# A change to a kernel

A Trainium2 kernel in raw Bass for eight cores. Each change is traced through the code before it is run; then its result is given, and at the end why.

## The inputs

From the reference program:

~~~python
kernel_name = 'mk_conv_seq_d2_conv_nchw64_778ff8'
_drawn_inputs = setup_inputs
def setup_inputs(seed: int = 0):
    np.random.seed(seed)
    _w = jnp.asarray
    def _rec_inputs():
        import jax
        import jax.numpy as jnp
        _gk = jax.random.key(seed)
        x = -0.0009438 + 1 * jax.random.normal(jax.random.fold_in(_gk, 1), (2, 64, 96, 96), jnp.float32)
        return x
    x = _rec_inputs()
    def _L0_conv_setup():
        import jax, jax.numpy as jnp
        import numpy as np
        B, C, IC, H, W = (2, 64, 32, 96, 96)
        key = jax.random.key(seed)
        ks = jax.random.split(key, 8)
        s_in = 1.0 / np.sqrt(C)
        s_ic = 1.0 / np.sqrt(IC)
        return {'x': jax.random.normal(ks[0], (B, C, H, W), dtype=jnp.float32), 'Wg': jax.random.uniform(ks[1], (IC, C), jnp.float32, -s_in, s_in), 'bg': jax.random.uniform(ks[2], (IC,), jnp.float32, -s_in, s_in), 'Wt': jax.random.uniform(ks[3], (IC, C), jnp.float32, -s_in, s_in), 'bt': jax.random.uniform(ks[4], (IC,), jnp.float32, -s_in, s_in), 'Wp': jax.random.uniform(ks[5], (IC, C), jnp.float32, -s_in, s_in), 'bp': jax.random.uniform(ks[6], (IC,), jnp.float32, -s_in, s_in), 'Wo': jax.random.uniform(ks[7], (C, IC), jnp.float32, -s_ic, s_ic), 'bo': jax.random.uniform(jax.random.fold_in(key, 9), (C,), jnp.float32, -s_ic, s_ic)}
    _L0_conv_all = _L0_conv_setup()
    _L0_conv_in = {k: v for k, v in _L0_conv_all.items() if k in ('Wg', 'bg', 'Wt', 'bt', 'Wp', 'bp', 'Wo', 'bo', )}
    del _L0_conv_all
    def _L1_conv_setup():
        import jax, jax.numpy as jnp
        import numpy as np
        key = jax.random.key(seed)
        ks = jax.random.split(key, 7)
        B, C, H, W = (4, 64, 64, 64)
        C8 = C // 8
        return {'x': jax.random.normal(ks[0], (B, C, H, W), dtype=jnp.float32), 'Wq': jax.random.normal(ks[1], (C8, C), dtype=jnp.float32) * 0.05, 'bq': jax.random.normal(ks[2], (C8,), dtype=jnp.float32) * 0.05, 'Wk': jax.random.normal(ks[3], (C8, C), dtype=jnp.float32) * 0.05, 'bk': jax.random.normal(ks[4], (C8,), dtype=jnp.float32) * 0.05, 'Wv': jax.random.normal(ks[5], (C, C), dtype=jnp.float32) * 0.05, 'bv': jax.random.normal(ks[6], (C,), dtype=jnp.float32) * 0.05}
    _L1_conv_all = _L1_conv_setup()
    _L1_conv_in = {k: v for k, v in _L1_conv_all.items() if k in ('Wq', 'bq', 'Wk', 'bk', 'Wv', 'bv', )}
    del _L1_conv_all
    return {
        "x": x,
        "L0_conv_Wg": _L0_conv_in["Wg"],
        "L0_conv_bg": _L0_conv_in["bg"],
        "L0_conv_Wt": _L0_conv_in["Wt"],
        "L0_conv_bt": _L0_conv_in["bt"],
        "L0_conv_Wp": _L0_conv_in["Wp"],
        "L0_conv_bp": _L0_conv_in["bp"],
        "L0_conv_Wo": _L0_conv_in["Wo"],
        "L0_conv_bo": _L0_conv_in["bo"],
        "L1_conv_Wq": _L1_conv_in["Wq"],
        "L1_conv_bq": _L1_conv_in["bq"],
        "L1_conv_Wk": _L1_conv_in["Wk"],
        "L1_conv_bk": _L1_conv_in["bk"],
        "L1_conv_Wv": _L1_conv_in["Wv"],
        "L1_conv_bv": _L1_conv_in["bv"],
    }
def setup_inputs(seed=0):
    import zlib
    import numpy as np
    out = dict(_drawn_inputs(seed))
    spreads = {}
    factors = {'L0_conv_bt': 4.802, 'L0_conv_bp': 8.0, 'L1_conv_bq': 8.0, 'L1_conv_bk': 8.0}
    for name, (base, spread) in spreads.items():
        noise = np.random.default_rng([zlib.crc32(name.encode()), seed]).standard_normal(out[name].shape)
        drawn = base * np.exp(spread * noise) if base else spread * noise
        out[name] = jnp.asarray(drawn.astype(out[name].dtype))
    for name, factor in factors.items():
        out[name] = (out[name] * factor).astype(out[name].dtype)
    return out
~~~

## The kernel

This version passes the check below. Parts that the changes do not touch are left out, as marked.

~~~python
from contextlib import ExitStack
import concourse.bass as bass
from concourse import mybir
F32 = mybir.dt.float32
F32R = mybir.dt.float32r
ALU = mybir.AluOpType
ACT = mybir.ActivationFunctionType
AX = mybir.AxisListType
CORES = 8
C = 64
D = 32
DQ = 8
BANK = 512
K = 128
P3 = 3 * D
W_BT, W_BP = 0, 1
W_T = 2
W_P = W_T + 2 * P3
W_FIRST = W_P + 2 * P3
W_QK = W_FIRST
W_G = W_QK + 4 * D
W_V = W_G + 2 * D
W_O = W_V + 2 * C
W_BG = W_O + 4 * C
W_BV = W_BG + D
W_BQK = W_BV + C
W_BO, W_LOW, W_BLOW = W_BQK + 1, W_BQK + 2, W_BQK + 3
W_COLS = W_BQK + 4
def attention_kernel(nc, x, wpack, out):
    H = x.shape[1]
    N = 2 * H
    OWN = out.shape[1]
    T = N // 128
    TH = T // 2
    CH = H // BANK
    assert H % BANK == 0 and N % 128 == 0
    PARTS = CH
    PW = H // PARTS
    AU = -(-H // (2 * BANK))
    AW = [H // (4 * AU) * 2 + 2 * (u < H % (4 * AU) // 4) for u in range(AU)]
    A_AT = [2 * sum(AW[:u]) for u in range(AU)]
    A_UNITS = T * AU
    A_LEAD = 3
    RAW = 4
    assert 2 * sum(AW) == H and max(AW) <= BANK
    UW = 3 * BANK
    THIRDS = N // (2 * UW)
    QW = UW // 4
    QZ = BANK - QW
    ZE = 4
    P_SLOTS = 4
    TT = T // THIRDS
    B_UNITS = THIRDS * T * 2
    assert THIRDS * 2 * UW == N
    X1 = H // QW
    X_SETS = X1 // 4
    X_SET = H // X_SETS
    VT = 4
    V_JOBS = TH // VT
    CHANGE = [("qk", 0), ("qk", 1), ("qk", 2), ("v", 0), *[("x1", k) for k in range(4, 8)], ("qk", 3), ("v", 1),
              ("x1", 8), ("x1", 9), ("qk", 4), ("x1", 10), ("qk", 5), ("x1", 11), ("qk", 6), ("qk", 7), ("v", 2),
              ("qk", 8), ("qk", 9), ("scores", 0), ("qk", 10), ("qk", 11)]
    QK_BANKS = 3
    V_EARLY = sum(name == "v" for name, _ in CHANGE)
    V_AFTER = {j: V_EARLY + j - 1 for j in range(1, 1 + V_JOBS - V_EARLY)}
    assert X1 == 12 and V_JOBS % V_EARLY == 0
    BLOCKS = N // BANK
    OWN_BLOCKS = OWN // BANK
    EXTRA = OWN - OWN_BLOCKS * BANK
# ... lines 70 to 73 left out
    CHUNKS = [first_a[:2], first_b[:2], [first_a[2], first_b[2]]] + [others[k:k + 2] for k in range(0, len(others), 2)]
    NJ = len(CHUNKS)
    OWN_CHUNKS = 3
    JW = 2 * BANK
    P_RING, X_RING = 3, 2
    GROUP = 4
    KEPT = 2 * GROUP
    PIECES = [(k, c) for k in range(OWN_BLOCKS) for c in range(2)]
    FILL_AT = ((1, 5), (1, 8), (2, 1), (2, 3))
    PW1 = BANK // 2
    FLUSH_AT = 7
    BUFFERS = 3
    SLOTS = []
# ... lines 87 to 94 left out
    with ctx:
        def sb(name, shape, dt=F32, stack=ctx):
            return stack.enter_context(nc.sbuf_tensor(name, shape, dt))
        def sem(name):
            return ctx.enter_context(nc.semaphore(name))
# ... lines 100 to 103 left out
        warm = sb("warm", [128, 128])
        warm_exp = sb("warm_exp", [128, 1])
        x_sb = sb("x_sb", [128, H])
        th = sb("th", [K, N], F32R)
        psd = sb("psd", [K, N], F32R)
        with ExitStack() as l0:
            ph = sb("ph", [K, N], F32R, l0)
            gT = sb("gT", [128, T * D], F32, l0)
            part = sb("part", [128, T, AU], F32, l0)
            negmax = sb("negmax", [128, T], F32, l0)
            nmh = sb("nmh", [128, T], F32R, l0)
            nml = sb("nml", [128, T], F32, l0)
            nmT = sb("nmT", [TT, THIRDS, 2, 128], F32R, l0)
            with ExitStack() as pass_a:
                absd = sb("absd", [128, AU, 2, BANK], F32, pass_a)
                raw = sb("raw", [P3, RAW, BANK], F32, pass_a)
            with ExitStack() as pass_b:
                p0 = sb("p0", [128, P_SLOTS, UW], F32, pass_b)
                psum_p = sb("psum_p", [128, 2, 2, 4, QW], F32, pass_b)
                z_sb = sb("z_sb", [128, 2, QW], F32, pass_b)
                yn = sb("yn", [128, 2 * THIRDS, QW], F32, pass_b)
        with ExitStack() as l1:
            qk_hi = sb("qk_hi", [128, QK_BANKS, QW], F32R, l1)
            qk = sb("qk", [128, H], F32R, l1)
            vT = sb("vT", [128, T * C], F32, l1)
            p1 = sb("p1", [128, P_RING, 2, JW], F32, l1)
            p1_third = sb("p1_third", [128, X_RING, JW], F32, l1)
            p1_extra = sb("p1_extra", [128, KEPT, 2, EXTRA], F32, l1)
            vw = sb("vw", [128, KEPT, OWN_CHUNKS, C], F32, l1)
            stat = sb("stat", [128, 2, 4 * NJ + 3], F32, l1)
        ps = ctx.enter_context(nc.psum_tensor("ps", [128, 8, BANK], F32))
        warm_zero = sem("warm_zero")
        w_in, w_rest_in = sem("w_in"), sem("w_rest_in")
        x_in = [sem(f"x_in{k}") for k in range(PARTS)]
        id_zero, ident_done, ones_done, w_half_done = sem("id_zero"), sem("ident_done"), sem("ones_done"), sem("w_half_done")
        ones_rows = sem("ones_rows")
        proj_mm, proj_hi, proj_lo = sem("proj_mm"), sem("proj_hi"), sem("proj_lo")
        d_mm, d_read, s_mm, s_max = sem("d_mm"), sem("d_read"), sem("s_mm"), sem("s_max")
        late_hi, late_lo, g_done = sem("late_hi"), sem("late_lo"), sem("g_done")
        nm_done, nm_hi, nm_lo, nm_t, nm_copied = (sem(n) for n in ("nm_done", "nm_hi", "nm_lo", "nm_t", "nm_copied"))
        nm_in = [sem(f"nm_in{k}") for k in range(THIRDS)]
        st_mm, p_exp, p_summed, p_used = sem("st_mm"), sem("p_exp"), sem("p_summed"), sem("p_used")
        y_copied, z_mm, z_copied, z_inv, y_done = (sem(n) for n in ("y_copied", "z_mm", "z_copied", "z_inv", "y_done"))
        wo_mm, x1_done = sem("wo_mm"), sem("x1_done")
        q_zero, qk_mm, qk_hi_done, qk_done, k_in = (sem(n) for n in ("q_zero", "qk_mm", "qk_hi_done", "qk_done", "k_in"))
        q_in = [sem(f"q_in{k}") for k in range(X_SETS)]
        v_mm, v_out, v_done, last_vw_done = (sem(n) for n in ("v_mm", "v_out", "v_done", "last_vw_done"))
        t_mm, t_max, t_exp = sem("t_mm"), sem("t_max"), sem("t_exp")
        m_min, m_exp, m_sum, m_inv, vw_done = (sem(n) for n in ("m_min", "m_exp", "m_sum", "m_inv", "vw_done"))
        extra_kept, fill_mm, flush_mm, flush_added, own_added = (sem(n) for n in ("extra_kept", "fill_mm", "flush_mm", "flush_added", "own_added"))
        result_out = sem("result_out")
        FIRST_CHUNKS = 2
        FIRST_TILES = FIRST_CHUNKS * BANK // 128
        jobs = [("sum", 0), ("diff", 0), ("theta", 0), ("sum", 1), ("diff", 1), ("theta", 1)]
        def job_bank(k):
            return (2, 3, 6, 0, 1, 4)[k]
        GT = 3
        BLOCK_UNITS = BANK // 128 * AU
        AT_UNIT = {}
        psi = [(name, c) for c in range(FIRST_CHUNKS, CH) for name in ("psum", "pdiff")]
        for k, item in enumerate(psi[1:]):
            AT_UNIT[max(k, 2 * k - 2)] = item
        for k in range(2, BLOCKS):
            AT_UNIT[BLOCK_UNITS * (k - 2) + (13 if k > 2 else 24)] = ("theta", k)
        for k in range(BLOCKS):
            AT_UNIT[BLOCK_UNITS * k + 3 if k > 1 else 27 + 3 * k] = ("phi", k)
        for k in range(THIRDS - 1):
            AT_UNIT[AU * TT * (k + 1) + 18] = ("maxima", k)
        free = [BLOCK_UNITS * k + 18 for k in range(BLOCKS) if BLOCK_UNITS * k + 18 not in AT_UNIT]
        for k in range(TH // GT):
            AT_UNIT[free[k]] = ("g", GT * k)
        A_ORDER = [psi[0], ("diff", 0)]
        issued, since = 1, BANK
        for g in range(A_UNITS):
            since = 0 if g in AT_UNIT else since + 1
            lead = min(A_LEAD - 1 if since < 3 else A_LEAD, 1 + g // 2)
            ahead = range(issued, min(g + lead + 1, A_UNITS))
            issued += len(ahead)
            A_ORDER += [("sum", g)] + ([AT_UNIT[g]] if since == 0 else []) + [("diff", k) for k in ahead]
        RING = [item for item in A_ORDER if item[0] != "sum"]
        LATE = [item for item in RING if item[0] in ("theta", "phi", "psum", "pdiff")]
        def a_unit(g):
            return (g % FIRST_TILES, g // FIRST_TILES) if g < FIRST_TILES * AU else divmod(g, AU)
        def psd_items(u):
            last = -(-(A_AT[u] + 2 * AW[u]) // BANK) - 1
            return LATE.index(("pdiff", last)) + 1 if last >= FIRST_CHUNKS else 0
        stacks = {"theta": (th, W_T, 1, W_BT), "phi": (ph, W_P, 2, W_BP)}
        def ring_banks(d):
            return ps[:, 4 * (d % 2) + 2:4 * (d % 2) + 4, :]
        def stack_weights(name, k):
            half = k // CH
            return w[:, stacks[name][1] + half * P3:stacks[name][1] + (half + 1) * P3]
        def block_of_x(k):
            return x_sb[:, k % CH * BANK:(k % CH + 1) * BANK]
        def split_target(name, c):
            if name in ("sum", "diff", "psum", "pdiff"):
                at = int(name in ("diff", "pdiff")) * H + c * BANK
                return psd[0:P3, at:at + BANK], 2, W_BP if name in ("sum", "psum") else None
            dst, _, lo, bias = stacks[name]
            return dst[0:P3, c * BANK:(c + 1) * BANK], lo, bias
        def by_array(g):
            return g % (2 * T) // 2 % ZE == ZE - 1
        def unit(g):
            return ps[:, 3 * (g % 2):3 * (g % 2) + 3, :]
        def v_bank(k):
            return ps[:, 7 if k <= V_EARLY else 6 + (k - V_EARLY - 1) % 2, :]
        def buffer(r):
            return ps[:, 2 * (r % BUFFERS):2 * (r % BUFFERS) + 2, :]
        def count(r, kind):
            return sum(s[0] == kind for s in SLOTS[:r + 1])
        NM, SS, EE, ES, MIN, SUM, INV = 0, NJ, 2 * NJ, 3 * NJ, 4 * NJ, 4 * NJ + 1, 4 * NJ + 2
        block = ctx.enter_context(nc.Block())
        @block.sync
        def _(sp):
            sp.dma_start(w[:, 0:W_FIRST], wpack[:, 0:W_FIRST]).then_inc(w_in, 16)
            for k in range(PARTS):
                sp.dma_start(x_sb[:, k * PW:(k + 1) * PW], x[:, k * PW:(k + 1) * PW]).then_inc(x_in[k], 16)
            sp.dma_start(w[:, W_FIRST:W_COLS], wpack[:, W_FIRST:W_COLS]).then_inc(w_rest_in, 16)
            for third in range(THIRDS):
                if third < THIRDS - 1:
                    sp.wait_ge(d_read, RING.index(("maxima", third)) + 1)
                else:
                    sp.wait_ge(nm_copied, 1)
                for k in range(2):
                    sp.dma_start(th[P3 + k:P3 + k + 1, third * TT * 128:(third + 1) * TT * 128].bitcast(F32)
                                 .rearrange("a (t n) -> a t n", n=128),
                                 nmT[:, third, k, :].bitcast(F32)).then_inc(nm_in[third], 16)
            def move(dst, group, at, end):
                h = group % 2
                return sp.dma_start(dst[0:D, h * H + at:h * H + end].bitcast(F32),
                                    qk[D * group:D * group + D, at:end].bitcast(F32))
            sp.wait_ge(s_max, A_UNITS)
            for r in range(D, P3, D):
                sp.dma_start(psd[r:r + D, :].bitcast(F32).rearrange("p (a n) -> p a n", n=128),
                             warm[0:D, :].unsqueeze(1).broadcast_to((D, N // 128, 128))).then_inc(q_zero, 16)
            for k in range(X_SETS):
                sp.wait_ge(qk_done, 4 * (k + 1))
                move(psd, 0, k * X_SET, (k + 1) * X_SET).then_inc(q_in[k], 16)
                move(psd, 1, k * X_SET, (k + 1) * X_SET).then_inc(q_in[k], 16)
                if k == 0:
                    move(th, 2, 0, X_SET).then_inc(q_in[k], 16)
            move(th, 2, X_SET, H).then_inc(k_in, 16)
            move(th, 3, 0, H).then_inc(k_in, 16)
            parts = [(k * BANK, (k + 1) * BANK, own_added, k + 1) for k in range(OWN_BLOCKS)]
            parts += [(OWN_BLOCKS * BANK, OWN, flush_added, T // GROUP)]
            for at, end, done, n in parts:
                sp.wait_ge(done, n)
                sp.dma_start(out[:, at:end], x_sb[:, at:end]).then_inc(result_out, 16)
            sp.wait_ge(result_out, 16 * len(parts))
        @block.tensor
        def _(pe):
            pe.wait_ge(warm_zero, 1)
            for _ in range(12):
                nc.tensor.matmul(ps[:, 7, 0:128], warm[:, :], warm[:, :], start=True, stop=True)
            pe.wait_ge(w_in, 16)
            pe.wait_ge(w_half_done, 4)
            for k, (name, c) in enumerate(jobs):
                if name == "sum":
                    pe.wait_ge(x_in[c], 16)
                lhs = w_half[:, int(name == "diff"), :] if name in ("sum", "diff") else stack_weights(name, c)
                nc.tensor.matmul(ps[0:P3, job_bank(k), :], lhs, block_of_x(c), start=True, stop=True).then_inc(proj_mm, 1)
            def half_unit(k, g, banks):
                t, u = a_unit(g)
                for c in range(2):
                    col = A_AT[u] + c * AW[u]
                    mm = nc.tensor.matmul(banks[:, c, 0:AW[u]], th[0:P3, t * 128:(t + 1) * 128],
                                          psd[0:P3, k * H + col:k * H + col + AW[u]], start=True, stop=True)
                return mm
            for n, (name, k) in enumerate(A_ORDER):
                if name == "sum":
                    if k == 1:
                        pe.wait_ge(proj_lo, len(jobs))
                    if k >= 2:
                        pe.wait_ge(s_max, k - 1)
                    half_unit(0, k, ps[:, 4 * (k % 2):4 * (k % 2) + 2, :]).then_inc(s_mm, 1)
                    continue
                d = RING.index((name, k))
                if d >= 2:
                    pe.wait_ge(d_read, d - 1)
                banks = ring_banks(d)
                if name == "diff":
                    if k % BLOCK_UNITS == 0 and k >= 2 * BLOCK_UNITS:
                        pe.wait_ge(late_lo, LATE.index(("theta", k // BLOCK_UNITS)) + 1)
                    if k == 0:
                        pe.wait_ge(proj_lo, len(jobs) - 1)
                    elif k < FIRST_TILES * AU and k % FIRST_TILES == 0:
                        pe.wait_ge(late_lo, psd_items(k // FIRST_TILES))
                    mm = half_unit(1, k, banks)
                elif name == "maxima":
                    pe.wait_ge(ident_done, 1)
                    pe.wait_ge(nm_lo, k + 1)
                    nc.tensor.transpose(banks[0:TT, 0, 0:128], nmh[:, k * TT:(k + 1) * TT].bitcast(F32), ident[:, :])
                    mm = nc.tensor.transpose(banks[0:TT, 0, 128:256], nml[:, k * TT:(k + 1) * TT], ident[:, :])
                elif name == "g":
                    pe.wait_ge(w_rest_in, 16)
                    for t in range(GT):
                        mm = nc.tensor.matmul(banks[:, 0, t * 2 * D:(t + 1) * 2 * D],
                                              x_sb[:, (k + t) * 128:(k + t + 1) * 128], w[:, W_G:W_G + 2 * D],
                                              start=True, stop=True)
                else:
                    if d == 0:
                        pe.wait_ge(proj_lo, 2)
                    if name == "psum":
                        pe.wait_ge(x_in[k], 16)
                    lhs = w_half[:, int(name == "pdiff"), :] if name in ("psum", "pdiff") else stack_weights(name, k)
                    mm = nc.tensor.matmul(banks[0:P3, 0, :], lhs, block_of_x(k), start=True, stop=True)
                mm.then_inc(d_mm, 1)
            pe.wait_ge(s_max, A_UNITS)
            pe.wait_ge(d_read, len(RING))
            pe.wait_ge(late_lo, len(LATE))
            pe.wait_ge(ones_rows, 1)
            pe.wait_ge(ones_done, 1)
            pe.wait_ge(g_done, 1)
            def scores0(g):
                third, i = divmod(g, 2 * T)
                t, h = divmod(i, 2)
                if i == 0:
                    pe.wait_ge(nm_in[third], 32)
                for c in range(3):
                    at = (third * 2 + h) * UW + c * BANK
                    mm = nc.tensor.matmul(unit(g)[:, c, :], ph[0:P3 + 2, t * 128:(t + 1) * 128],
                                          th[0:P3 + 2, at:at + BANK],
                                          start=True, stop=True)
                mm.then_inc(st_mm, 1)
            def products0(g):
                i = g % (2 * T)
# ... lines 330 to 334 left out
                if by_array(g):
                    for q in range(4):
                        mm = nc.tensor.matmul(ps[D * q:D * q + D, 6 + g % 2, QW:BANK], ones[:, :],
                                              p0[:, g % P_SLOTS, (q + 1) * QW - QZ:(q + 1) * QW],
                                              start=False, stop=False, skip_group_check=True)
                mm.then_inc(p_used, 1)
            def column_sums(third):
                pe.wait_ge(p_summed, (third + 1) * 2 * T)
# ... lines 343 to 348 left out
                for u in range(2):
                    for q in range(4):
                        mm = nc.tensor.matmul(ps[D * q:D * q + D, 6 + u, 0:QW - QZ], ones[:, :],
                                              psum_p[:, third % 2, u, q, 0:QW - QZ],
                                              start=True, stop=True, skip_group_check=True)
                mm.then_inc(z_mm, 1)
            def project_out(k):
                if k >= 4:
                    pe.wait_ge(x1_done, k - 3)
                pe.wait_ge(y_done, 2 * THIRDS - 2 + k // 4)
                for h in range(2):
                    mm = nc.tensor.matmul(ps[C * h:C * h + C, k % 4, 0:QW],
                                          w[:, W_O + C * (k % 4):W_O + C * (k % 4 + 1)],
                                          yn[:, THIRDS * h + k // 4, :], start=True, stop=True)
                mm.then_inc(wo_mm, 1)
# ... lines 364 to 384 left out
            def project_qk(k):
                if k >= QK_BANKS:
                    pe.wait_ge(qk_done, k - QK_BANKS + 1)
                pe.wait_ge(x1_done, k + 1)
                nc.tensor.matmul(ps[:, 4 + k % QK_BANKS, 0:QW], w[:, W_QK:W_QK + 4 * D],
                                 x_sb[:, k * QW:(k + 1) * QW], start=True, stop=True).then_inc(qk_mm, 1)
            def project_v(k):
                if k == V_EARLY + 1:
                    pe.wait_ge(qk_done, X1)
                elif k:
                    pe.wait_ge(v_out, k if k <= V_EARLY else k - 1)
                pe.wait_ge(x1_done, -(-(k + 1) * VT * 128 // QW))
                for t in range(VT):
                    mm = nc.tensor.matmul(v_bank(k)[:, t * 2 * C:(t + 1) * 2 * C],
                                          x_sb[:, (k * VT + t) * 128:(k * VT + t + 1) * 128],
                                          w[:, W_V:W_V + 2 * C], start=True, stop=True)
                mm.then_inc(v_mm, 1)
            for k in range(1, 4):
                project_out(k)
            column_sums(THIRDS - 1)
            def scores1(r):
                _, t, j = SLOTS[r]
                if t == 0 and j in (0, 3, 6):
                    pe.wait_ge(q_in[j // 3], 16 * (3 if j == 0 else 2))
                if t == 0 and j == 0:
                    pe.wait_ge(q_zero, 32)
                for c in range(2):
                    at = CHUNKS[j][c] * BANK
                    mm = nc.tensor.matmul(buffer(r)[:, c, :], th[0:P3, t * 128:(t + 1) * 128], psd[0:P3, at:at + BANK],
                                          start=True, stop=True)
                mm.then_inc(t_mm, 1)
            for name, k in CHANGE:
                if name == "x1":
                    project_out(k)
                elif name == "qk":
                    if k == 2:
                        pe.wait_ge(z_copied, THIRDS)
                    project_qk(k)
                elif name == "v":
# ... lines 424 to 426 left out
            def fill(t, piece):
                k, c = PIECES[piece]
                if piece == 0:
                    pe.wait_ge(*((vw_done, t + 1) if t < T - 1 else (last_vw_done, 1)))
                for h in range(2):
                    mm = nc.tensor.matmul(ps[C * h:C * h + C, 6 + k, c * PW1:(c + 1) * PW1], vw[:, t % KEPT, h, :],
                                          p1[:, t % P_RING, h, k * BANK + c * PW1:k * BANK + (c + 1) * PW1],
                                          start=(t == 0 and c == 0), stop=(t == T - 1), skip_group_check=True)
                mm.then_inc(fill_mm, 1)
            for r, (kind, t, j) in enumerate(SLOTS):
                if r >= BUFFERS:
# ... lines 438 to 441 left out
                if kind == "flush":
# ... lines 443 to 447 left out
                    for n in range(GROUP):
# ... lines 449 to 452 left out
                        for h in range(2):
                            mm = nc.tensor.matmul(buffer(r)[C * h:C * h + C, 0, 0:EXTRA], vw[:, at, 2, :],
                                                  p1_extra[:, at, h, :], start=(n == 0), stop=(n == GROUP - 1))
                    mm.then_inc(flush_mm, 1)
                    continue
                if t == 0 and j == 2:
# ... lines 459 to 470 left out
        def _(act):
            act.wait_ge(warm_zero, 1)
            nc.scalar.activation(warm_exp[:, :], warm[:, 0:1], ACT.Exp)
            act.wait_ge(w_in, 16)
            for k, (name, c) in enumerate(jobs):
                dst, _, bias = split_target(name, c)
                act.wait_ge(proj_mm, k + 1)
                if bias is None:
                    ins = nc.scalar.activation(dst, ps[0:P3, job_bank(k), :], ACT.Copy)
                else:
                    ins = nc.scalar.activation(dst, ps[0:P3, job_bank(k), :], ACT.Identity, bias=w[0:P3, bias:bias + 1])
                ins.then_inc(proj_hi, 1)
            def maxima_out(k, bank):
                return nc.scalar.activation(nmT[:, k], bank[0:TT, 0:256].rearrange("p (r n) -> p r n", r=2), ACT.Copy)
            for d, (name, k) in enumerate(RING):
                act.wait_ge(d_mm, d + 1)
                banks = ring_banks(d)
                if name == "diff":
                    u = a_unit(k)[1]
                    if k >= AU:
                        act.wait_ge(s_max, k - AU + 1)
                    nc.scalar.activation(absd[:, k % AU, :, 0:AW[u]], banks[:, :, 0:AW[u]], ACT.Abs).then_inc(d_read, 1)
                elif name == "maxima":
                    maxima_out(k, banks[:, 0, :]).then_inc(d_read, 1)
                elif name == "g":
                    nc.scalar.activation(
                        gT[:, :].rearrange("p (h t d) -> p h t d", h=2, d=D)[:, :, k:k + GT, :],
                        banks[:, 0, 0:2 * GT * D].rearrange("p (t h d) -> p h t d", h=2, d=D), ACT.Copy)\
                        .then_inc(d_read, 1)
                else:
                    n = LATE.index((name, k))
                    _, _, bias = split_target(name, k)
                    if n >= RAW:
                        act.wait_ge(late_lo, n - RAW + 1)
                    if bias is None:
                        ins = nc.scalar.activation(raw[:, n % RAW, :], banks[0:P3, 0, :], ACT.Copy)
                    else:
                        ins = nc.scalar.activation(raw[:, n % RAW, :], banks[0:P3, 0, :], ACT.Identity,
                                                   bias=w[0:P3, bias:bias + 1])
                    ins.then_inc(d_read, 1)
            def products_out(third):
                act.wait_ge(p_used, (third + 1) * 2 * T)
                nc.scalar.activation(yn[:, third * 2:third * 2 + 2, :], ps[:, 6:8, 0:QW], ACT.Copy).then_inc(y_copied, 1)
            def sums_out(third):
                act.wait_ge(z_mm, third + 1)
                if third:
                    act.wait_ge(y_done, 2 * third)
                nc.scalar.activation(z_sb[:, :, 0:QW - QZ], ps[:, 6:8, 0:QW - QZ], ACT.Copy)
                nc.scalar.activation(z_sb[:, :, QW - QZ:QW], ps[:, 6:8, QW:BANK], ACT.Copy).then_inc(z_copied, 1)
            for g in range(B_UNITS):
                third, i = divmod(g, 2 * T)
                if g == 2:
                    act.wait_ge(nm_t, 1)
                    maxima_out(THIRDS - 1, ps[:, 6, :]).then_inc(nm_copied, 1)
                if third and i == 2:
                    products_out(third - 1)
                if third and i == 3:
                    sums_out(third - 1)
                act.wait_ge(st_mm, g + 1)
                if g >= P_SLOTS:
                    act.wait_ge(p_used, g - P_SLOTS + 1)
                    act.wait_ge(p_summed, g - P_SLOTS + 1)
                nc.scalar.activation(p0[:, g % P_SLOTS, :], unit(g).rearrange("p a n -> p (a n)"), ACT.Exp)\
                    .then_inc(p_exp, 1)
            products_out(THIRDS - 1)
            sums_out(THIRDS - 1)
            def qk_high(k):
                act.wait_ge(qk_mm, k + 1)
                if k >= QK_BANKS:
                    act.wait_ge(qk_done, k - QK_BANKS + 1)
                nc.scalar.activation(qk_hi[:, k % QK_BANKS, :], ps[:, 4 + k % QK_BANKS, 0:QW], ACT.Identity,
                                     bias=w[:, W_BLOW:W_BLOW + 1], scale=w[:, W_LOW:W_LOW + 1]).then_inc(qk_hi_done, 1)
            def v_copy(k):
                act.wait_ge(v_mm, k + 1)
                nc.scalar.activation(vT[:, :].rearrange("p (h t d) -> p h t d", h=2, d=C)[:, :, k * VT:(k + 1) * VT, :],
                                     v_bank(k).rearrange("p (t h d) -> p h t d", h=2, d=C), ACT.Copy).then_inc(v_out, 1)
            for name, k in CHANGE:
                if name == "qk":
# ... lines 549 to 551 left out
            def factors(t):
                st = stat[:, t % 2, :]
                act.wait_ge(m_min, t + 1)
                if t >= 2:
                    act.wait_ge(vw_done, t - 1)
                nc.scalar.activation(st[:, EE:EE + NJ], st[:, NM:NM + NJ], ACT.Exp,
                                     bias=st[:, MIN:MIN + 1], scale=-1.0).then_inc(m_exp, 1)
# ... lines 559 to 584 left out
        def _(dve):
# ... lines 586 to 604 left out
            def maxima(k):
                cols = slice(k * TT, (k + 1) * TT)
                dve.wait_ge(s_max, AU * TT * (k + 1))
                nc.vector.tensor_reduce(negmax[:, cols], part[:, cols, :], AX.X, ALU.max, negate=True).then_inc(nm_done, 1)
                dve.wait_ge(nm_done, k + 1)
                nc.vector.tensor_copy(nmh[:, cols], negmax[:, cols]).then_inc(nm_hi, 1)
                dve.wait_ge(nm_hi, k + 1)
                nc.vector.tensor_tensor(nml[:, cols], negmax[:, cols], nmh[:, cols].bitcast(F32), ALU.subtract)\
                    .then_inc(nm_lo, 1)
# ... lines 614 to 624 left out
            def normalise(third, u):
                n = 2 * third + u + 1
                dve.wait_ge(z_copied, third + 1)
                dve.wait_ge(y_copied, third + 1)
                nc.vector.reciprocal(z_sb[:, u, :], z_sb[:, u, :]).then_inc(z_inv, 1)
                dve.wait_ge(z_inv, n)
                y = yn[:, third * 2 + u, :]
                nc.vector.tensor_tensor(y, y, z_sb[:, u, :], ALU.mult).then_inc(y_done, 1)
# ... lines 633 to 647 left out
            def add_x(k):
                dve.wait_ge(wo_mm, k + 1)
                xs = x_sb[:, k * QW:(k + 1) * QW]
                nc.vector.scalar_tensor_tensor(out=xs, in0=ps[:, k % 4, 0:QW], scalar=w[:, W_BO:W_BO + 1],
                                               in1=xs, op0=ALU.add, op1=ALU.add).then_inc(x1_done, 1)
            def chunk_max(r):
                _, t, j = SLOTS[r]
                dve.wait_ge(t_mm, count(r, "scores"))
                nc.vector.tensor_reduce(stat[:, t % 2, NM + j:NM + j + 1], buffer(r).rearrange("p a n -> p (a n)"),
                                        AX.X, ALU.max, negate=True).then_inc(t_max, 1)
            def qk_split(k):
                dve.wait_ge(qk_hi_done, k + 1)
                nc.vector.scalar_tensor_tensor(
                    out=qk[:, k * QW:(k + 1) * QW], in0=ps[:, 4 + k % QK_BANKS, 0:QW], scalar=w[:, W_BQK:W_BQK + 1],
                    in1=qk_hi[:, k % QK_BANKS, :].bitcast(F32), op0=ALU.add, op1=ALU.subtract).then_inc(qk_done, 1)
# ... lines 663 to 678 left out
            def inverse(t):
                st = stat[:, t % 2, :]
                dve.wait_ge(m_exp, t + 1)
                dve.wait_ge(t_exp, (t + 1) * NJ)
                nc.vector.tensor_tensor_reduce(out=st[:, ES:ES + NJ], in0=st[:, EE:EE + NJ], in1=st[:, SS:SS + NJ],
                                               scale=1.0, scalar=0.0, op0=ALU.mult, op1=ALU.add,
                                               accum_out=st[:, SUM:SUM + 1]).then_inc(m_sum, 1)
                dve.wait_ge(m_sum, t + 1)
                if t >= 2:
                    dve.wait_ge(vw_done, t - 1)
                nc.vector.reciprocal(st[:, INV:INV + 1], st[:, SUM:SUM + 1]).then_inc(m_inv, 1)
            def weigh_last_v():
                st = stat[:, (T - 1) % 2, :]
                dve.wait_ge(m_inv, T)
                dve.wait_ge(v_done, V_JOBS // V_EARLY)
                for j in range(OWN_CHUNKS):
                    ins = nc.vector.tensor_scalar(vw[:, (T - 1) % KEPT, j, :], vT[:, (T - 1) * C:T * C],
                                                  st[:, EE + j:EE + j + 1], st[:, INV:INV + 1], ALU.mult, ALU.mult)
                ins.then_inc(last_vw_done, 1)
            def add_own(k):
                dve.wait_ge(fill_mm, len(PIECES) * (T - 1) + 2 * (k + 1))
                xs = x_sb[:, k * BANK:(k + 1) * BANK]
                nc.vector.tensor_tensor(xs, ps[:, 6 + k, :], xs, ALU.add).then_inc(own_added, 1)
            for r, (kind, t, j) in enumerate(SLOTS):
                if kind == "flush":
# ... lines 704 to 711 left out
                    xs = x_sb[:, OWN_BLOCKS * BANK:OWN]
                    nc.vector.tensor_tensor(xs, buffer(r)[:, 0, 0:EXTRA], xs, ALU.add).then_inc(flush_added, 1)
                    continue
                st = stat[:, t % 2, :]
                if r:
                    chunk_max(r)
                if j == NJ - 1:
                    dve.wait_ge(t_max, (t + 1) * NJ)
                    nc.vector.tensor_reduce(st[:, MIN:MIN + 1], st[:, NM:NM + NJ], AX.X, ALU.min).then_inc(m_min, 1)
                if t and j == 1:
                    inverse(t - 1)
        @block.gpsimd
        def _(pool):
            nc.gpsimd.memset(ones[:, :], 1.0).then_inc(ones_done, 1)
            nc.gpsimd.memset(ident[:, :], 0.0).then_inc(id_zero, 1)
            pool.wait_ge(id_zero, 1)
            nc.gpsimd.affine_select(out=ident[:, :], in_=ident[:, :], compare_op=ALU.not_equal, fill=1.0, base=0,
                                    pattern=[[-1, 128]], channel_multiplier=1).then_inc(ident_done, 1)
            pool.wait_ge(ident_done, 1)
            for n, (name, k) in enumerate(LATE):
                dst, lo, _ = split_target(name, k)
                pool.wait_ge(d_read, RING.index((name, k)) + 1)
                if n:
                    pool.wait_ge(late_lo, n)
                nc.gpsimd.tensor_copy(dst, raw[:, n % RAW, :]).then_inc(late_hi, 1)
                to = dst[D * lo:D * lo + D, :]
                pool.wait_ge(late_hi, n + 1)
                nc.gpsimd.tensor_tensor(to, raw[D * lo:D * lo + D, n % RAW, :],
                                        to.bitcast(F32), ALU.subtract).then_inc(late_lo, 1)
                if n == 2 * (CH - FIRST_CHUNKS) + 2:
                    nc.gpsimd.memset(ph[P3:P3 + 2, :].bitcast(F32), 1.0).then_inc(ones_rows, 1)
            pool.wait_ge(d_read, RING.index(("g", TH - GT)) + 1)
            pool.wait_ge(late_lo, len(LATE))
            tiles = gT[:, :].rearrange("p (t d) -> p t d", d=D)
            nc.gpsimd.tensor_tensor(tiles, tiles, w[:, W_BG:W_BG + D].unsqueeze(1).broadcast_to((128, T, D)), ALU.add)\
                .then_inc(g_done, 1)
            def weigh_v(t):
                st = stat[:, t % 2, :]
                pool.wait_ge(m_inv, t + 1)
                for j in range(OWN_CHUNKS):
                    ins = nc.gpsimd.tensor_scalar(vw[:, t % KEPT, j, :], vT[:, t * C:(t + 1) * C],
                                                  st[:, EE + j:EE + j + 1], st[:, INV:INV + 1], ALU.mult, ALU.mult)
                ins.then_inc(vw_done, 1)
            for k in range(0, V_JOBS, V_EARLY):
                pool.wait_ge(v_out, k + V_EARLY)
                part_of_v = vT[:, :].rearrange("p (h t d) -> p h t d", h=2, d=C)[:, :, k * VT:(k + V_EARLY) * VT, :]
                nc.gpsimd.tensor_tensor(part_of_v, part_of_v, w[:, W_BV:W_BV + C].unsqueeze(1).unsqueeze(1)
                                        .broadcast_to((128, 2, V_EARLY * VT, C)), ALU.add).then_inc(v_done, 1)
            pool.wait_ge(v_done, V_JOBS // V_EARLY)
            for t in range(T):
                if t >= KEPT:
                    pool.wait_ge(flush_mm, t // GROUP - 1)
                if t:
                    weigh_v(t - 1)
                pool.wait_ge(t_exp, t * NJ + OWN_CHUNKS)
                nc.gpsimd.tensor_copy(p1_extra[:, t % KEPT, :, :],
                                      p1_third[:, t % X_RING, :].rearrange("p (h n) -> p h n", h=2)[:, :, 0:EXTRA])\
# ... lines 769 to 772 left out
    for col, bias_col, W, b in ((W_T, W_BT, Wt, bt), (W_P, W_BP, Wp, bp)):
# ... lines 774 to 779 left out
        rows = slice(C * half, C * half + C)
        for at, W, b, low in ((D * half, Wq, bq, 1), (D * (2 + half), Wk, bk, 2)):
# ... lines 782 to 796 left out
def kernel(**inputs):
# ... lines 798 to 801 left out
    B, _, HH, WW = a["x"].shape
    N = HH * WW
# ... lines 804 to 809 left out
    for core in range(CORES):
        b, s = divmod(core, shares)
        order = np.roll(np.arange(N), -s * own)
        mine, rest = order[:own], order[own:]
        order = np.concatenate([mine[:own // 2], rest[:len(rest) // 2], mine[own // 2:], rest[len(rest) // 2:]])
        halves = xf[b][:, order].reshape(C, 2, N // 2).transpose(1, 0, 2).reshape(2 * C, N // 2)
        maps.append({"x": np.ascontiguousarray(halves), "wpack": wpack})
    nc = bacc.Bacc("TRN2", target_bir_lowering=False, num_devices=CORES)
    aps = [nc.dram_tensor(n, v.shape, mybir.dt.from_np(v.dtype), kind="ExternalInput").ap() for n, v in maps[0].items()]
    out = nc.dram_tensor("out", (2 * C, own // 2), F32, kind="ExternalOutput").ap()
# ... lines 820 to 825 left out
~~~

## The check

Each version is built for the chip and then run in the instruction-level simulator with its race detector on. The run must end, and the outputs must be finite and agree with the reference within bounds. A version can fail by a data race, a semaphore race, a deadlock, NaN or inf, wrong values, a read of memory that it has not written, or a refusal by the build. The simulator fills memory that was never written with NaN and refuses most reads of bytes that still belong to an earlier tile. The race detector takes semaphore waits and drains, with what follows from them, as order. Queue order serves between TensorE's matmuls and transposes, except in the row-tile case below; on another engine it does not order a compute instruction's write after an earlier compute instruction's read, whatever the distance. It also counts as data races, when nothing orders them, two engines on one PSUM bank and 32-partition quadrant, reads included; two matmuls from different row tiles of one tiling mode into one bank and quadrant; and two Pool instructions in which different Q7 cores both read or both write the same 16 partitions, the cores being counted from each operand's start partition. A wait on an engine's compute instruction covers its earlier compute instructions. Most reads of SBUF or PSUM bytes last written under another tensor's name are refused, padding included.

## Change 1, to the kernel above

~~~diff
--- before.py
+++ after.py
@@ -41,7 +41,7 @@
     A_AT = [2 * sum(AW[:u]) for u in range(AU)]
     A_UNITS = T * AU
     A_LEAD = 3
-    RAW = 4
+    RAW = 3
     assert 2 * sum(AW) == H and max(AW) <= BANK
     UW = 3 * BANK
     THIRDS = N // (2 * UW)
@@ -116,7 +116,8 @@
             nmT = sb("nmT", [TT, THIRDS, 2, 128], F32R, l0)
             with ExitStack() as pass_a:
                 absd = sb("absd", [128, AU, 2, BANK], F32, pass_a)
-                raw = sb("raw", [P3, RAW, BANK], F32, pass_a)
+                raw = sb("raw", [P3, 2 * (CH - 2) + RAW, BANK], F32, pass_a)
+                phi_raw = sb("phi_raw", [P3, BANK], F32, pass_a)
             with ExitStack() as pass_b:
                 p0 = sb("p0", [128, P_SLOTS, UW], F32, pass_b)
                 psum_p = sb("psum_p", [128, 2, 2, 4, QW], F32, pass_b)
@@ -136,7 +137,8 @@
         w_in, w_rest_in = sem("w_in"), sem("w_rest_in")
         x_in = [sem(f"x_in{k}") for k in range(PARTS)]
         id_zero, ident_done, ones_done, w_half_done = sem("id_zero"), sem("ident_done"), sem("ones_done"), sem("w_half_done")
-        ones_rows = sem("ones_rows")
+        ones_rows, rest_zero = sem("ones_rows"), sem("rest_zero")
+        phi_sum, phi_hi, phi_lo = sem("phi_sum"), sem("phi_hi"), sem("phi_lo")
         proj_mm, proj_hi, proj_lo = sem("proj_mm"), sem("proj_hi"), sem("proj_lo")
         d_mm, d_read, s_mm, s_max = sem("d_mm"), sem("d_read"), sem("s_mm"), sem("s_max")
         late_hi, late_lo, g_done = sem("late_hi"), sem("late_lo"), sem("g_done")
@@ -153,7 +155,7 @@
         extra_kept, fill_mm, flush_mm, flush_added, own_added = (sem(n) for n in ("extra_kept", "fill_mm", "flush_mm", "flush_added", "own_added"))
         result_out = sem("result_out")
         FIRST_CHUNKS = 2
-        FIRST_TILES = FIRST_CHUNKS * BANK // 128
+        FIRST_TILES = 16
         jobs = [("sum", 0), ("diff", 0), ("theta", 0), ("sum", 1), ("diff", 1), ("theta", 1)]
         def job_bank(k):
             return (2, 3, 6, 0, 1, 4)[k]
@@ -161,17 +163,17 @@
         BLOCK_UNITS = BANK // 128 * AU
         AT_UNIT = {}
         psi = [(name, c) for c in range(FIRST_CHUNKS, CH) for name in ("psum", "pdiff")]
-        for k, item in enumerate(psi[1:]):
-            AT_UNIT[max(k, 2 * k - 2)] = item
+        for at, item in zip((4, 6, 8, 13, 17, 21, 25, 30, 34, 38, 42, 48, 53), psi[1:]):
+            AT_UNIT[at] = item
         for k in range(2, BLOCKS):
-            AT_UNIT[BLOCK_UNITS * (k - 2) + (13 if k > 2 else 24)] = ("theta", k)
-        for k in range(BLOCKS):
-            AT_UNIT[BLOCK_UNITS * k + 3 if k > 1 else 27 + 3 * k] = ("phi", k)
+            AT_UNIT[{2: 0, 3: 2, 4: 57}.get(k, BLOCK_UNITS * k - 34)] = ("theta", k)
+        for at, k in zip((72, 79, 92, 99), [h * CH + c for h in range(2) for c in range(FIRST_CHUNKS)]):
+            AT_UNIT[at] = ("phi", k)
         for k in range(THIRDS - 1):
             AT_UNIT[AU * TT * (k + 1) + 18] = ("maxima", k)
-        free = [BLOCK_UNITS * k + 18 for k in range(BLOCKS) if BLOCK_UNITS * k + 18 not in AT_UNIT]
         for k in range(TH // GT):
-            AT_UNIT[free[k]] = ("g", GT * k)
+            AT_UNIT[116 + BLOCK_UNITS * k] = ("g", GT * k)
+        assert len(AT_UNIT) == len(psi) - 1 + BLOCKS - 2 + 2 * FIRST_CHUNKS + THIRDS - 1 + TH // GT
         A_ORDER = [psi[0], ("diff", 0)]
         issued, since = 1, BANK
         for g in range(A_UNITS):
@@ -182,6 +184,12 @@
             A_ORDER += [("sum", g)] + ([AT_UNIT[g]] if since == 0 else []) + [("diff", k) for k in ahead]
         RING = [item for item in A_ORDER if item[0] != "sum"]
         LATE = [item for item in RING if item[0] in ("theta", "phi", "psum", "pdiff")]
+        PASSING = [item for item in LATE if item not in psi]
+        DERIVED = [(c, h) for c in range(FIRST_CHUNKS, CH) for h in range(2)]
+        DERIVE_FROM = LATE.index(psi[-1]) + 1
+        assert DERIVE_FROM + len(DERIVED) <= len(LATE)
+        def raw_slot(item):
+            return psi.index(item) if item in psi else len(psi) + PASSING.index(item) % RAW
         def a_unit(g):
             return (g % FIRST_TILES, g // FIRST_TILES) if g < FIRST_TILES * AU else divmod(g, AU)
         def psd_items(u):
@@ -219,6 +227,10 @@
             for k in range(PARTS):
                 sp.dma_start(x_sb[:, k * PW:(k + 1) * PW], x[:, k * PW:(k + 1) * PW]).then_inc(x_in[k], 16)
             sp.dma_start(w[:, W_FIRST:W_COLS], wpack[:, W_FIRST:W_COLS]).then_inc(w_rest_in, 16)
+            sp.wait_ge(warm_zero, 1)
+            for rest in (th, psd):
+                sp.dma_start(rest[P3:K, :].bitcast(F32).rearrange("p (a n) -> p a n", n=128),
+                             warm[P3:K, :].unsqueeze(1).broadcast_to((K - P3, N // 128, 128))).then_inc(rest_zero, 16)
             for third in range(THIRDS):
                 if third < THIRDS - 1:
                     sp.wait_ge(d_read, RING.index(("maxima", third)) + 1)
@@ -264,10 +276,11 @@
                 nc.tensor.matmul(ps[0:P3, job_bank(k), :], lhs, block_of_x(c), start=True, stop=True).then_inc(proj_mm, 1)
             def half_unit(k, g, banks):
                 t, u = a_unit(g)
+                rows = P3 if g < FIRST_TILES * AU else K
                 for c in range(2):
                     col = A_AT[u] + c * AW[u]
-                    mm = nc.tensor.matmul(banks[:, c, 0:AW[u]], th[0:P3, t * 128:(t + 1) * 128],
-                                          psd[0:P3, k * H + col:k * H + col + AW[u]], start=True, stop=True)
+                    mm = nc.tensor.matmul(banks[:, c, 0:AW[u]], th[0:rows, t * 128:(t + 1) * 128],
+                                          psd[0:rows, k * H + col:k * H + col + AW[u]], start=True, stop=True)
                 return mm
             for n, (name, k) in enumerate(A_ORDER):
                 if name == "sum":
@@ -282,8 +295,12 @@
                     pe.wait_ge(d_read, d - 1)
                 banks = ring_banks(d)
                 if name == "diff":
-                    if k % BLOCK_UNITS == 0 and k >= 2 * BLOCK_UNITS:
+                    if k == FIRST_TILES * AU:
+                        pe.wait_ge(rest_zero, 32)
+                    if k % BLOCK_UNITS == 0 and k >= FIRST_TILES * AU:
                         pe.wait_ge(late_lo, LATE.index(("theta", k // BLOCK_UNITS)) + 1)
+                    if FIRST_CHUNKS * BANK // 128 <= k < FIRST_TILES and k % (BANK // 128) == 0:
+                        pe.wait_ge(late_lo, LATE.index(("theta", k // (BANK // 128))) + 1)
                     if k == 0:
                         pe.wait_ge(proj_lo, len(jobs) - 1)
                     elif k < FIRST_TILES * AU and k % FIRST_TILES == 0:
@@ -311,6 +328,7 @@
             pe.wait_ge(s_max, A_UNITS)
             pe.wait_ge(d_read, len(RING))
             pe.wait_ge(late_lo, len(LATE))
+            pe.wait_ge(phi_lo, len(DERIVED))
             pe.wait_ge(ones_rows, 1)
             pe.wait_ge(ones_done, 1)
             pe.wait_ge(g_done, 1)
@@ -410,7 +428,7 @@
                     pe.wait_ge(q_zero, 32)
                 for c in range(2):
                     at = CHUNKS[j][c] * BANK
-                    mm = nc.tensor.matmul(buffer(r)[:, c, :], th[0:P3, t * 128:(t + 1) * 128], psd[0:P3, at:at + BANK],
+                    mm = nc.tensor.matmul(buffer(r)[:, c, :], th[:, t * 128:(t + 1) * 128], psd[:, at:at + BANK],
                                           start=True, stop=True)
                 mm.then_inc(t_mm, 1)
             for name, k in CHANGE:
@@ -498,14 +516,14 @@
                         banks[:, 0, 0:2 * GT * D].rearrange("p (t h d) -> p h t d", h=2, d=D), ACT.Copy)\
                         .then_inc(d_read, 1)
                 else:
-                    n = LATE.index((name, k))
+                    slot = raw_slot((name, k))
                     _, _, bias = split_target(name, k)
-                    if n >= RAW:
-                        act.wait_ge(late_lo, n - RAW + 1)
+                    if (name, k) in PASSING[RAW:]:
+                        act.wait_ge(late_lo, LATE.index(PASSING[PASSING.index((name, k)) - RAW]) + 1)
                     if bias is None:
-                        ins = nc.scalar.activation(raw[:, n % RAW, :], banks[0:P3, 0, :], ACT.Copy)
+                        ins = nc.scalar.activation(raw[:, slot, :], banks[0:P3, 0, :], ACT.Copy)
                     else:
-                        ins = nc.scalar.activation(raw[:, n % RAW, :], banks[0:P3, 0, :], ACT.Identity,
+                        ins = nc.scalar.activation(raw[:, slot, :], banks[0:P3, 0, :], ACT.Identity,
                                                    bias=w[0:P3, bias:bias + 1])
                     ins.then_inc(d_read, 1)
             def products_out(third):
@@ -728,17 +746,34 @@
             nc.gpsimd.affine_select(out=ident[:, :], in_=ident[:, :], compare_op=ALU.not_equal, fill=1.0, base=0,
                                     pattern=[[-1, 128]], channel_multiplier=1).then_inc(ident_done, 1)
             pool.wait_ge(ident_done, 1)
+            def derive_phi(n):
+                c, h = DERIVED[n]
+                halves = [raw[:, raw_slot((name, c)), :] for name in ("psum", "pdiff")]
+                dst, lo, _ = split_target("phi", h * CH + c)
+                if n:
+                    pool.wait_ge(phi_lo, n)
+                nc.gpsimd.tensor_tensor(phi_raw[:, :], halves[0], halves[1], ALU.subtract if h else ALU.add)\
+                    .then_inc(phi_sum, 1)
+                pool.wait_ge(phi_sum, n + 1)
+                nc.gpsimd.tensor_copy(dst, phi_raw[:, :]).then_inc(phi_hi, 1)
+                to = dst[D * lo:D * lo + D, :]
+                pool.wait_ge(phi_hi, n + 1)
+                nc.gpsimd.tensor_tensor(to, phi_raw[D * lo:D * lo + D, :], to.bitcast(F32), ALU.subtract)\
+                    .then_inc(phi_lo, 1)
             for n, (name, k) in enumerate(LATE):
                 dst, lo, _ = split_target(name, k)
+                slot = raw_slot((name, k))
                 pool.wait_ge(d_read, RING.index((name, k)) + 1)
                 if n:
                     pool.wait_ge(late_lo, n)
-                nc.gpsimd.tensor_copy(dst, raw[:, n % RAW, :]).then_inc(late_hi, 1)
+                nc.gpsimd.tensor_copy(dst, raw[:, slot, :]).then_inc(late_hi, 1)
                 to = dst[D * lo:D * lo + D, :]
                 pool.wait_ge(late_hi, n + 1)
-                nc.gpsimd.tensor_tensor(to, raw[D * lo:D * lo + D, n % RAW, :],
+                nc.gpsimd.tensor_tensor(to, raw[D * lo:D * lo + D, slot, :],
                                         to.bitcast(F32), ALU.subtract).then_inc(late_lo, 1)
-                if n == 2 * (CH - FIRST_CHUNKS) + 2:
+                if DERIVE_FROM <= n < DERIVE_FROM + len(DERIVED):
+                    derive_phi(n - DERIVE_FROM)
+                if n == DERIVE_FROM:
                     nc.gpsimd.memset(ph[P3:P3 + 2, :].bitcast(F32), 1.0).then_inc(ones_rows, 1)
             pool.wait_ge(d_read, RING.index(("g", TH - GT)) + 1)
             pool.wait_ge(late_lo, len(LATE))
~~~

### Trace

1. Hunks in order.
- `RAW` goes from 4 to 3.
- `raw` gets `2 * (CH - 2) + RAW` slots, and `phi_raw` is new in `pass_a`.
- Semaphores `rest_zero`, `phi_sum`, `phi_hi`, `phi_lo` are new.
- `FIRST_TILES` goes from 8 to 16. `AT_UNIT` has new places for psi, theta, phi, g.
- `PASSING`, `DERIVED`, `DERIVE_FROM`, `raw_slot` are new.
- SP fills rows 96 to 127 of `th` and `psd` from `warm`.
- `half_unit` contracts over 128 rows from unit 80. The diff waits change, and `phi_lo` is awaited before pass B.
- `scores1` contracts over 128 rows.
- ACT writes `raw` by `raw_slot`.
- Pool gains `derive_phi`, and the `ones_rows` memset moves.

2. Numbers. N = 9216, H = 4608, CH = 9, T = 72, AU = 5, A_UNITS = 360, BLOCKS = 18, BLOCK_UNITS = 20, THIRDS = 3, TT = 24. AW is 462, 462, 460, 460, 460.

3. Space. `raw` is 17 slots of 2048 B = 34816 B, `phi_raw` 2048 B, `absd` 20480 B: `pass_a` totals 57344 B. `pass_b` is 24576 + 24576 + 3072 + 9216 = 61440 B over the same addresses, so the peak does not rise. Pass B writes follow PE's `pe.wait_ge(late_lo, len(LATE))` and `pe.wait_ge(phi_lo, len(DERIVED))` through `st_mm`, so the last reads of `raw` and `phi_raw` are ordered before `p0`.

4. `AT_UNIT` places. psi[1:] has 13 items on 13 places. theta 2, 3, 4 are at 0, 2, 57; theta 5 to 17 at 66, 86, ..., 306. phi is at 72, 79, 92, 99; maxima at 138 and 258; g at 116, 136, ..., 336. None coincide: 13 + 16 + 4 + 2 + 12 = 47, so the new assert holds.

5. Are the operands of early units ready? diff 8 waits for theta 2 and diff 12 for theta 3, both issued earlier. diff 16 (u = 1, columns to 1848) needs pdiff 3, which is at unit 8. diff 32 needs pdiff 5, at 25. diff 48 needs pdiff 7, at 42. diff 64 needs pdiff 8, at 53. With a lead of at most 3 each is issued first on PE, so no wait is on something behind it. diff 80 waits for theta 4 (57) and diff 100 for theta 5 (66). This part cannot lock up.

6. Who guards `x_sb` for the moved projections? In the shared branch PE waits only here: `if name == "psum": pe.wait_ge(x_in[k], 16)`. The jobs wait for `x_in[0]` and `x_in[1]`. The start of `A_ORDER` is psum 2 (waits `x_in[2]`), diff 0, then sum 0, theta 2, sum 1, sum 2 and theta 3, with diffs between. theta 2 reads block 2, covered by psum 2.

7. theta 3 at unit 2 reads `block_of_x(3)`, which is `x_sb[:, 1536:2048]`. Its DMA increments `x_in[3]` alone, since PARTS = 9 and PW = 512. The first wait on `x_in[3]` is at psum 3 = psi[2], which is now at unit 6. Before the change psum 3 was at unit 1 and theta 3 at unit 33, so psum 3 covered it.

8. Does another wait imply that chunk 3 has landed? theta 3 passes `d_read`, which rests on ACT reading earlier ring items; those rest on `proj_lo`, `x_in[0..2]` and `w_in`. None involves `x_in[3]`. `x_in[2]` does not serve: it is raised by chunk 2's DMA alone, and SP issues chunk 3's after that one. DVE's opening lines are left out; no printed line there is seen to await `x_in`. The matmul's read of block 3 and the DMA's write are unordered on every schedule. If the DMA were late enough the read would also meet unwritten bytes, but the chunk directly follows chunk 2, while several matmuls and their evacuations come between.

9. theta 4 at unit 57 follows psum 4 (13), and theta 5 at 66 follows psum 5 (21). phi 0, 1, 9, 10 read blocks 0 and 1. Blocks 6 to 8 are awaited by unit 48. Only theta 3 has moved ahead of its guard.

10. Rows 96 to 127. `rest_zero` is awaited at 32 before diff 80, the first 128-row read. The later `nmT` DMA into `th[96:98]` follows `d_read` of maxima 0, which PE issues after that wait, so the two writes are ordered. It writes columns 0 to 3071, while units from 138 read tile 27 onwards, columns from 3456. `psd` rows there stay zero, so these rows add zero in `scores1` too, and all `th` values there are finite.

11. `raw` slots. The 14 psi slots are written once each and never reused. Passing items reuse a slot three back, awaited by `late_lo` of that item. psum + pdiff and psum - pdiff have the form of the two halves of phi, with the bias in psum alone; the building of `w_half` is left out.

12. `derive_phi` against its Pool neighbours. DERIVE_FROM is 16 (14 psi plus theta 2 and 3), and LATE has 34 items, so derivations run at n = 16 to 29. The last instruction works on partitions 64 to 95 from start partition 64, so it falls to cores 0 and 1. The following loop trip waits `late_lo` n, raised before the derivation, and then copies rows 0 to 95, where cores 4 and 5 take 64 to 95.

13. Is that pair closed? No wait on `phi_lo` stands between the two, and the Trainium skill's GPSIMD page says consecutive Pool instructions are no barrier between cores. The bytes differ (`ph` against `th`), but the check counts different cores writing the same 16 partitions. The reverse gap exists as well: the first sum of `derive_phi` does not await the preceding `late_lo`; with a theta item before it, cores 0 and 1 hold rows 32 to 63, which cores 2 and 3 take in the sum. This is a second probable data race.

14. The memset of `ph[96:98]` meets no derived write, as those stop at row 95, and later `late_lo` waits cover it before the gT addition.

15. Weighing. The build, space and waits look sound. The unguarded read of `x_sb` block 3 by theta 3 comes first, early in pass A, and is unordered on every schedule; the Pool core overlap follows later and is of the same class. A read of unwritten bytes is the less likely form of the first fault. The forecast is a data race.

Verdict before the run: it fails with a data race (chance of passing: 4 in 100).

### Result

The version failed with a data race.

~~~text
RaceCondition: Single-core race (core 0)
READ(x_sb) without proper synchronization with prior op WRITE(x_sb) that updates x_in3 to 16, but this READ only waited on x_in3 >= 0. The prior op is SDMA packets on HWDGE queue of SP (qSPDynamicHW) engines 0,1,2,3,4,5,6,7,8,9,10,11,12,13,14,15 (#4 on engine 0).
Prior Instruction I-56 :  SP DMACopy out=[dt.float32@x_sb_set+1536:[[4608, 128], [1, 512]]] in=[dt.float32@x_set+1536:[[4608, 128], [1, 512]]] queue=qSPDynamicHW mode=Copy oob_is_err=True cce_op=AluOpType.bypass single_packet=False ant_dge_precooked=True  update:S[x_in3]+=16
Current Instruction I-145 :  PE Matmult wait:S[d_read]>=4 out=[dt.float32@ps_set+3072:[[4096, 96], [1, 512]]] in=[dt.float32@x_sb_set+1536:[[4608, 128], [1, 512]], dt.float32@w_set+2:[[1062, 128], [1, 96]]] start_tensor_calc=True stop_tensor_calc=True tile_size=(128, 128) tile_position=(0, 0)  update:S[d_mm]++1
~~~

## Trying a fix

Step 7 found it: `I-145` is theta 3's matmul on `x_sb` columns 1536 to 2047, with no wait on `x_in3`, against DMA `I-56`. The theta branch needs its own wait by block. The Pool gaps of step 13 need `late_lo` before and `phi_lo` after each derivation.

~~~diff
--- before.py
+++ after.py
@@ -321,6 +321,6 @@
                     if d == 0:
                         pe.wait_ge(proj_lo, 2)
-                    if name == "psum":
-                        pe.wait_ge(x_in[k], 16)
+                    if name in ("psum", "theta"):
+                        pe.wait_ge(x_in[k % CH], 16)
                     lhs = w_half[:, int(name == "pdiff"), :] if name in ("psum", "pdiff") else stack_weights(name, k)
                     mm = nc.tensor.matmul(banks[0:P3, 0, :], lhs, block_of_x(k), start=True, stop=True)
@@ -751,6 +751,5 @@
                 halves = [raw[:, raw_slot((name, c)), :] for name in ("psum", "pdiff")]
                 dst, lo, _ = split_target("phi", h * CH + c)
-                if n:
-                    pool.wait_ge(phi_lo, n)
+                pool.wait_ge(late_lo, DERIVE_FROM + n + 1)
                 nc.gpsimd.tensor_tensor(phi_raw[:, :], halves[0], halves[1], ALU.subtract if h else ALU.add)\
                     .then_inc(phi_sum, 1)
@@ -761,4 +760,5 @@
                 nc.gpsimd.tensor_tensor(to, phi_raw[D * lo:D * lo + D, :], to.bitcast(F32), ALU.subtract)\
                     .then_inc(phi_lo, 1)
+                pool.wait_ge(phi_lo, n + 1)
             for n, (name, k) in enumerate(LATE):
                 dst, lo, _ = split_target(name, k)
~~~

Theta 3 now follows the DMA of block 3, which depends on nothing in pass A. Derivation n runs after `late_lo` has gained DERIVE_FROM + n + 1 counts, and its trailing wait orders the next copy, so both new Pool waits are satisfied by earlier Pool instructions and cannot lock up. No space or tensor changes. The remaining risk lies in left-out lines, such as how `w_half` is built or what DVE awaits, which the first fault may have hidden. Chance of passing: 84 in 100.

The patched version passed the check.

The run confirms that the theta wait and the two Pool waits leave nothing to report; the patched version was not run on a chip. The theta wait cures the reported race, and the derived phi blocks and new schedule stay. It is redundant for every theta but theta 3. The Pool waits give up only cores running ahead around each derivation. No run tested them alone, so their need is not proven.

## Why change 1 failed

The rule is in the code and the message: the matmul that reads a block must itself be ordered after the increment of that block's `x_in`. `x_in[2]` does not stand in: it is raised by chunk 2's DMA alone, and SP issues chunk 3's after that one. Before the change psum 3, at unit 1, carried the wait for theta 3, at unit 33, by queue order on PE. A chip is exposed too: nothing makes chunk 3 land first. No run on a chip shows a wrong value.

The trace in hindsight. Steps 6 to 8 decided it; the message confirms that no wait on `x_in[3]`, printed or left out, orders this read. The counts recomputed agree: 47 places, DERIVE_FROM 16, 57344 and 61440 bytes.

One part is false. Step 13 says "The bytes differ (`ph` against `th`)", but the next copy writes `ph` in four trips, for phi 0, 1, 9 and 10; the columns still differ, so the core overlap it described stands.

That second fault is unconfirmed, since the run stopped at the first and the patched version closed both together: `derive_phi` there first waits for `late_lo` to reach `DERIVE_FROM + n + 1` and ends with a wait for `phi_lo`. Step 8 rested partly on DVE lines left out, and said so.

To carry over. When a reordering moves one consumer of a DMA-loaded block ahead of another, check that the moved instruction is still ordered after that block's increment, by its own wait, by a wait still ahead of it in the queue or through a chain of waits; it may only have borrowed the other's wait through queue order.
